# A change to a kernel

A Trainium2 kernel in raw Bass. Each change is traced through the code before it is run; then its result is given, and at the end why.

## The inputs

The reference program's inputs, by name, type and shape:

~~~text
x: float32 [8, 256, 128]
ctx_1024: float32 [8, 256, 128]
L0_attn_W_qkv: float32 [384, 128]
L0_attn_b_qkv: float32 [384]
L0_attn_W_out: float32 [128, 128]
L0_attn_b_out: float32 [128]
L0_xattn_Wq: float32 [128, 128]
L0_xattn_bq: float32 [128]
L0_xattn_Wk: float32 [128, 128]
L0_xattn_bk: float32 [128]
L0_xattn_Wv: float32 [128, 128]
L0_xattn_bv: float32 [128]
L0_ffn_scores: float32 [512, 8]
L0_ffn_expert_weights: float32 [512, 2]
L0_ffn_top_experts: int32 [512, 2]
L0_ffn_w1: float32 [128, 1024]
L0_ffn_w2: float32 [1024, 128]
L1_attn_W_qkv: float32 [384, 128]
L1_attn_b_qkv: float32 [384]
L1_xattn_Wq: float32 [128, 128]
L1_xattn_bq: float32 [128]
L1_xattn_Wk: float32 [128, 128]
L1_xattn_bk: float32 [128]
L1_xattn_Wv: float32 [128, 128]
L1_xattn_bv: float32 [128]
L1_xattn_Wo: float32 [128, 128]
L1_xattn_bo: float32 [128]
L1_ffn_routing_token: float32 [128]
L1_ffn_gamma_l: float32 [128]
L1_ffn_w1_l: float32 [64, 128]
L1_ffn_b1_l: float32 [64]
L1_ffn_w2_l: float32 [128, 64]
L1_ffn_b2_l: float32 [128]
L1_ffn_gamma_h: float32 [128]
L1_ffn_w1_h: float32 [512, 128]
L1_ffn_b1_h: float32 [512]
L1_ffn_w2_h: float32 [128, 512]
L1_ffn_b2_h: float32 [128]
~~~

## The kernel

This version passes the check below. Parts that the changes do not touch are left out, as marked.

~~~python
import concourse.bass as bass
from concourse import mybir
from contextlib import ExitStack
import numpy as np
fp32 = mybir.dt.float32
bf16 = mybir.dt.bfloat16
int32 = mybir.dt.int32
ALU = mybir.AluOpType
ACT = mybir.ActivationFunctionType
AX = mybir.AxisListType
B, S, D = 8, 256, 128
P = 128
NT = S // P
H, DH = 16, 8
# ... lines 15 to 20 stand in the diff
NG = H // G
EPS = 1e-5
L = 4
# ... lines 24 to 36 left out
FIRST = (0, B)
UP_AT = (2, 5, 8, 12, 14)
AHEAD = 2
AHEAD_C = 3
SELF = (0, 2)
def build(nc, t):
    ctx = ExitStack()
    with ctx:
        def sb(name, shape, dt=fp32):
            return ctx.enter_context(nc.sbuf_tensor(name + "_sb", shape, dt))
        def ps(name, shape, dt=fp32):
            return ctx.enter_context(nc.psum_tensor(name, shape, dt))
        def sem(name):
            return ctx.enter_context(nc.semaphore(name))
        x_all = sb("x_all", [P, B * NT, D])
        ctxT = sb("ctxT", [P, B * S])
        ident = sb("ident", [P, P])
        ident_bf = sb("ident_bf", [P, P], bf16)
# ... lines 55 to 61 stand in the diff
        rstd = sb("rstd", [P, 2, NT])
        xn = sb("xn", [P, 2, NT, D])
        xnT = sb("xnT", [P, 2, S])
        qkf = sb("qkf", [P, 2, 2, S])
        rest = sb("rest", [P, 2, S])
        parts = sb("parts", [P, 2, 2, 3, S], bf16)
        stack = sb("stack", [P, 3, 2, HP, S], bf16)
        def max_rows(s3, a):
            return stack[MAXROW::ROWS, s3, a]
        v_aug = sb("v_aug", [P, 4, NT, H, 32])
# ... lines 72 to 79 stand in the diff
        v_ctx = sb("v_ctx", [P, B, NT, D])
        v_one = sb("v_one", [P, 2, NT, D])
# ... lines 82 to 118 left out
        def row():
            first = next(rows_free)
# ... lines 121 to 141 left out
        s1_ps = [ps(f"s1_ps{i}", [P, NT, S]) for i in range(3)]
        s2_ps = [ps(f"s2_ps{i}", [P, NT, S]) for i in range(2)]
# ... lines 144 to 150 stand in the diff
        kv_psum, kv_copied, v_ctx_ready = sem("kv_psum"), sem("kv_copied"), sem("v_ctx_ready")
        ones_ready, stack_clear = sem("ones_ready"), sem("stack_clear")
        filled = [sem(f"filled{i}") for i in range(3)]
        v_aug_ready, pool_const = sem("v_aug_ready"), sem("pool_const")
        stats_ready, mv_ready, rstd_step, rstd_ready, xn_ready = (
            sem("stats_ready"), sem("mv_ready"), sem("rstd_step"), sem("rstd_ready"), sem("xn_ready"))
# ... lines 157 to 162 stand in the diff
        s2_psum, exp_ready, pv_psum, uT_ready = sem("s2_psum"), sem("exp_ready"), sem("pv_psum"), sem("uT_ready")
        u_psum, inv_ready, o_ready = sem("u_psum"), sem("inv_ready"), sem("o_ready")
        oT_psum, oT_ready, y_psum = sem("oT_psum"), sem("oT_ready"), sem("y_psum")
        biased, x_ready = sem("biased"), sem("x_ready")
        causal_step = sem("causal_step")
        sc_psum, mask_step, negmax1_ready, bias_ready, prob_ready = (
            sem("sc_psum"), sem("mask_step"), sem("negmax1_ready"), sem("bias_ready"), sem("prob_ready"))
        probT_psum, probT_ready, o1_psum, inv1_ready, x_mid = (
            sem("probT_psum"), sem("probT_ready"), sem("o1_psum"), sem("inv1_ready"), sem("x_mid"))
# ... lines 172 to 177 left out
        xr_ready, xrT_psum, xrT_ready, light_bias = sem("xr_ready"), sem("xrT_psum"), sem("xrT_ready"), sem("light_bias")
# ... lines 179 to 188 left out
        def has(n, lo):
            return lo <= n < lo + B
# ... lines 191 to 196 left out
        def v_count(n):
            return n + 1 if n < B else max(B, n + 1 - B)
        def in_middle(n):
            return B + AHEAD <= n < 3 * B + AHEAD_C
# ... lines 201 to 203 left out
        def at(lo, first, second):
            return second if lo else first
        def steps_of(lo):
            return range(-3, B) if lo == 0 else range(B - 1, 2 * B + 2)
        def item(m):
            return m if m < B else m + 2 * B
        def batch(n):
            return n % B if n < 2 * B else (n + FT // NT) % B
        def tiles(n):
            return slice(NT * batch(n), NT * batch(n) + NT)
        def last_tiles(b):
            return tiles(3 * B + b)
        def many(n):
            return n if n < B else n - 2 * B
# ... lines 218 to 223 stand in the diff
            return s1_ps[b % 2][:, 0, :].rearrange("p (t d) -> p t d", d=D)
        def light_bank(b):
# ... lines 226 to 231 stand in the diff
            eng.wait_ge(rest_ready, 2 * n + 2)
            eng.tensor_tensor(parts[:, u, :, 2, :], rest[:, :, :], parts[:, u, :, 1, :], ALU.subtract).then_inc(parts_ready, 1)
            eng.wait_ge(parts_ready, n + 1)
        @block.sync
        def _(sp):
            def load_x(c):
                tiles = slice(4 * c, 4 * c + 4)
# ... lines 239 to 245 stand in the diff
                sp.dma_start(max_rows(s3, 1), one_rows[:, :].unsqueeze(1).broadcast_to([2, HP, S])).then_inc(filled[s3], 16)
            sp.wait_ge(ones_ready, 1)
            fill_stack(0)
            load_x(1)
            sp.dma_start(w_att[:, 1:2, :, :], t["w_att"][1:2].rearrange("l w p d -> p l w d")).then_inc(w_cross_in, 16)
            def load_ctx(part):
                half = slice(part * B * S // 2, (part + 1) * B * S // 2)
                sp.dma_start(ctxT[:, half], t["ctxT"][:, half]).then_inc(ctx_in[part], 16)
# ... lines 254 to 274 left out
            def load_stack(n):
                u, s3 = n % 2, n % 3
# ... lines 277 to 295 left out
        def _(pool):
# ... lines 297 to 307 left out
            def clear_stack(s3):
                pool.memset(stack[:, s3].rearrange("p a h n -> p (a h n)").bitcast(fp32), 0.0).then_inc(stack_clear, 1)
            clear_stack(0)
            def rstd_step_(n):
                u = n % 2
                pool.wait_ge(mv_ready, NT * (n + 1))
                pool.tensor_scalar(rstd[:, u, :], mv[:, u, :, 1], EPS, None, ALU.add).then_inc(rstd_step, 1)
                pool.wait_ge(rstd_step, n + 1)
                pool.tensor_tensor(rstd[:, u, :], rstd[:, u, :], minus_half[:, 0:NT], ALU.pow).then_inc(rstd_ready, 1)
# ... lines 317 to 324 stand in the diff
            def v_ctx_bias(b):
                pool.wait_ge(kv_copied, 2 * b + 2)
                pool.tensor_tensor(v_ctx[:, b], v_ctx[:, b], b_vo[:, 1, 0:1, :].broadcast_to([P, NT, D]), ALU.add).then_inc(v_ctx_ready, 1)
            def z_norms(b):
# ... lines 329 to 332 left out
                pool.tensor_scalar(rs, var, EPS, None, ALU.add).then_inc(rn_step, 1)
# ... lines 334 to 377 left out
        def _(act):
# ... lines 379 to 384 left out
            def xnT_copy(n):
                bank = pv_ps[0] if in_middle(n) else prep_ps
                act.wait_ge(xnT_psum, n + 1)
                if n >= 2:
                    if (n - 2) // B == 1:
                        act.wait_ge(qk_psum, n - 1)
                    else:
                        act.wait_ge(v_psum, v_count(n - 2))
                act.activation(xnT[:, n % 2, :], bank[:, 0, :], ACT.Copy).then_inc(xnT_ready, 1)
            def qk_copy(n):
                act.wait_ge(qk_psum, n + 1)
                if n >= 2:
                    if B <= n - 2 < 3 * B:
                        act.wait_ge(sc_psum, n - 2 - B + 1)
                    else:
                        act.wait_ge(parts_ready, many(n - 2) + 1)
                if n == 0:
# ... lines 402 to 427 stand in the diff
            def hidden(q, f):
                c = NC * q + f
# ... lines 430 to 432 left out
                act.activation(d_hT[:, q % 2, f, :], up_bank(c), ACT.Gelu, bias=d_b1[:, f:f + 1]).then_inc(d_h_ready, 1)
            def oT_copy(n):
                act.wait_ge(oT_psum, n + 1)
                if n >= 2:
                    act.wait_ge(y_psum, n - 1)
                act.activation(oT[:, n % 2, :], out_ps[:, 0:S], ACT.Copy).then_inc(oT_ready, 1)
            def softmax_exps(n):
# ... lines 440 to 443 left out
                for k in range(NT):
                    w = P if n >= 2 * B and k == 0 else S
                    act.activation(prob[:, r % 2, k, 0:w], s1_ps[r % 2][:, k, 0:w], ACT.Exp, bias=negbias[:, r % 2, k:k + 1],
                                   scale=D ** -0.5, accum_out=den[:, r % 2, k:k + 1]).then_inc(prob_ready, 1)
# ... lines 448 to 463 left out
            for lo in MANY:
                if lo == B:
                    for i in range(B, 3 * B + 1):
                        expert = i == FFN_STEP
                        if expert:
# ... lines 469 to 475 left out
                            for n in ahead(i, 2):
                                xnT_copy(n)
                            expert_gelus(6, NF)
                        else:
# ... lines 480 to 486 stand in the diff
                                softmax_exps(i)
                            for n in ahead(i, 2):
                                xnT_copy(n)
                            if i == B:
                                oT_copy(B - 1)
                ups = 0
                kv_done = 0 if lo == 0 else B
                for i in steps_of(lo):
                    x = prepared(i, lo)
                    for h in range(H):
                        if has(i, lo):
                            exps(i, h)
                        if i == 2 * B and h in UP_AT:
                            if ups == 0:
                                act.wait_ge(d_in, 96)
# ... lines 502 to 528 stand in the diff
                act.wait_ge(shifted_ready, j + 1)
                act.activation(e_row[:, :], shifted[:, :], ACT.Exp).then_inc(e_ready, 1)
            def branch_copies(q):
                for b in (2 * q, 2 * q + 1):
                    act.wait_ge(d_y_psum, 2 * b + 1)
                    act.activation(heavy[:, NT * b:NT * b + NT, :], heavy_bank(b), ACT.Copy).then_inc(heavy_copied, 1)
                    act.wait_ge(d_y_psum, 2 * b + 2)
                    act.activation(x_all[:, last_tiles(b), :], light_bank(b), ACT.Copy).then_inc(light_done, 1)
# ... lines 537 to 549 left out
        def _(dve):
# ... lines 551 to 573 left out
            def ln_apply(n):
                u = n % 2
                dve.wait_ge(rstd_ready, n + 1)
                if n >= 2:
                    dve.wait_ge(xnT_psum, n - 1)
                for k in range(NT):
                    i = dve.tensor_scalar(xn[:, u, k, :], x_all[:, tiles(n).start + k, :], mv[:, u, k, 0:1], rstd[:, u, k:k + 1],
# ... lines 581 to 626 stand in the diff
                x2 = x_all[:, tiles(item(n)), :]
                dve.tensor_tensor(x2, out_ps[:, 0:S].rearrange("p (t d) -> p t d", d=D), x2, ALU.add).then_inc(x_ready, 1)
            def v_copy_one(n):
                r = n - B
                dve.wait_ge(v_psum, v_count(n))
                if r >= 2:
                    dve.wait_ge(o1_psum, r - 1)
                bank = pv_ps[1] if in_middle(n) else prep_ps
# ... lines 635 to 657 left out
            def residual_one(n):
                r, first = n - B, tiles(n).start
# ... lines 660 to 717 left out
            def fold_gamma():
                dve.wait_ge(d_in, 96)
                dve.tensor_scalar(d_w1[:, 0:NC - 1, :], d_w1[:, 0:NC - 1, :], gamma[:, 0:1], D ** 0.5, ALU.mult, ALU.mult).then_inc(d_folded, 1)
                dve.tensor_scalar(d_w1[:, NC - 1, :], d_w1[:, NC - 1, :], gamma[:, 1:2], D ** 0.5, ALU.mult, ALU.mult).then_inc(d_folded, 1)
                dve.memset(ones[:, :], 1.0).then_inc(s_row_ready, 1)
                dve.memset(k_inv[:, :], 1.0 / KEFF).then_inc(s_row_ready, 1)
                dve.memset(level[:, 0:1], S / KEFF * float(np.exp(LEVEL0))).then_inc(chain, 1)
            for lo in MANY:
                if lo == B:
# ... lines 727 to 737 stand in the diff
                            residual_one(i - 1)
                        if 0 < i - FFN_STEP <= FT:
                            f_residual(i - FFN_STEP - 1)
                        for n in ahead(i, 1):
# ... lines 742 to 749 stand in the diff
                            residual(B - 1)
                        if i == B + 3:
# ... lines 752 to 754 left out
                for i in steps_of(lo):
                    x = prepared(i, lo)
                    for h in range(H):
                        ln = x if lo else i + 3
                        if h == at(lo, 0, 1) and ln is not None:
                            ln_stats(ln)
                        if has(i + 1, lo):
                            row_max(i + 1, h)
                        if h == 2 and ln is not None:
# ... lines 764 to 778 stand in the diff
                            if h == 3:
                                z_norm_stats(i - 2 - B)
# ... lines 781 to 785 left out
            dve.tensor_copy(s_row[:, :], pv_ps[0][0:B, 0, :]).then_inc(s_row_ready, 1)
# ... lines 787 to 874 left out
        def _(pe):
            pe.wait_ge(pool_const, 4)
            def xn_transpose(n):
                u = n % 2
                bank = pv_ps[0] if in_middle(n) else prep_ps
                pe.wait_ge(xn_ready, n + 1)
                for k in range(NT):
                    i = pe.transpose(bank[:, 0, k * P:(k + 1) * P], xn[:, u, k, :], ident[:, :])
                i.then_inc(xnT_psum, 1)
            def qk_project(n):
                u, l = n % 2, n // B
                pe.wait_ge(xnT_ready, n + 1)
                if n == 0:
                    pe.wait_ge(w_in, 48)
                i = pe.matmul(prep_ps[:, 0, :], w_att[:, l, 0, :], xnT[:, u, :], start=True, stop=True)
                if l == 1:
                    i.then_inc(qk_psum, 1)
                    return
                pe.matmul(prep_ps[:, 1, :], w_att[:, l, 1, :], xnT[:, u, :] if l in SELF else ctxT[:, S * batch(n):S * batch(n) + S],
                          start=True, stop=True).then_inc(qk_psum, 1)
            def kv_project(b):
# ... lines 896 to 901 left out
                first = S * b
                pe.matmul(s2_ps[b % 2][:, 0, :], w_att[:, 1, 1, :], ctxT[:, first:first + S], start=True, stop=True)
                for k in range(NT):
                    i = pe.matmul(s2_ps[b % 2][:, 1, k * D:(k + 1) * D], ctxT[:, first + k * P:first + (k + 1) * P], w_att[:, 1, 2, :],
                                  start=True, stop=True)
                i.then_inc(kv_psum, 1)
            def v_project(n):
                u, l = n % 2, n // B
                bank = pv_ps[1] if in_middle(n) else prep_ps
                for k in range(NT):
# ... lines 912 to 971 stand in the diff
            def xr_transpose(b):
                pe.wait_ge(xr_ready, b + 1)
                for k in range(NT):
                    i = pe.transpose(prep_ps[:, 0, k * P:(k + 1) * P], xr[:, b % 2, k, :], ident[:, :])
                i.then_inc(xrT_psum, 1)
            def out_project(n):
                pe.wait_ge(oT_ready, n + 1)
                for k in range(NT):
                    i = pe.matmul(out_ps[:, k * D:(k + 1) * D], oT[:, n % 2, k * P:(k + 1) * P], w_att[:, item(n) // B, 3, :],
                                  start=True, stop=True)
                i.then_inc(y_psum, 1)
# ... lines 983 to 1002 left out
            def prob_transpose(n):
# ... lines 1004 to 1007 left out
                bank = s2_ps[r % 2][:, :, :].rearrange("p t q -> p (t q)")
# ... lines 1009 to 1050 left out
            for lo in MANY:
                if lo == B:
                    for i in range(B, 3 * B + 1):
                        if i == B:
                            weighted_sum(B - 1, 3)
# ... lines 1056 to 1062 stand in the diff
                        if expert:
                            expert_transpose()
# ... lines 1065 to 1071 stand in the diff
                        for n in ahead(i, 1):
                            pe.wait_ge(qk_ready, 2 * n)
                            qk_project(n)
                        if expert:
                            expert_up(4)
# ... lines 1077 to 1087 stand in the diff
                            expert_up(7)
                        if 0 < i - FFN_STEP <= FT:
# ... lines 1090 to 1092 left out
                        for n in ahead(i, 1):
                            if n >= 2 * B:
                                pe.wait_ge(v_ready, v_count(n - 1))
# ... lines 1096 to 1104 left out
                    pe.wait_ge(v_ready, v_count(3 * B + AHEAD_C - 1))
                ups = 0
                prep_free = (qk_ready, 2 * (3 * B + AHEAD_C)) if lo else None
                kv_done = 0 if lo == 0 else B
                for i in steps_of(lo):
                    x = prepared(i, lo)
                    if i == B:
# ... lines 1112 to 1127 stand in the diff
                                pe.wait_ge(xrT_ready, 2)
# ... lines 1129 to 1183 stand in the diff
                    i = pe.transpose(pv_ps[1][:, 0, k * B:(k + 1) * B], weight[:, k * P:(k + 1) * P], ident[0:B, 0:B])
                i.then_inc(w_psum, 1)
            def down(q):
                pe.wait_ge(xrT_ready, B)
# ... lines 1188 to 1211 left out
            pe.wait_ge(xrT_ready, B - 1)
            xr_transpose(B - 1)
            for q in range(5):
                if 1 <= q < 4:
                    pe.wait_ge(xrT_ready, 2 * q + 2)
                    up(q)
                if q >= 1:
                    down(q - 1)
def laid_out(i):
# ... lines 1221 to 1240 stand in the diff
    out["f_w2"] = i["L0_ffn_w2"].reshape(NF, P, D).transpose(1, 0, 2)
    out["f_ew"] = i["L0_ffn_expert_weights"].reshape(FT, P, 2).transpose(1, 0, 2)
    out["d_w1"] = np.concatenate([i["L1_ffn_w1_h"].T, pad(i["L1_ffn_w1_l"].T, 1)], 1).reshape(D, NC, P)
    out["d_w2"] = np.concatenate([i["L1_ffn_w2_h"].T, pad(i["L1_ffn_w2_l"].T, 0)], 0).reshape(NC, P, D).transpose(1, 0, 2)
    out["d_b1"] = np.concatenate([i["L1_ffn_b1_h"], pad(i["L1_ffn_b1_l"], 0)]).reshape(NC, P).T
    out["d_b2"] = np.stack([i["L1_ffn_b2_h"], i["L1_ffn_b2_l"]])
    out["gamma"] = np.stack([i["L1_ffn_gamma_h"], i["L1_ffn_gamma_l"]], -1)
# ... lines 1248 to 1259 left out
~~~

## The check

Each version is built for the chip and then run in the instruction-level simulator with its race detector on. The run must end, and the outputs must be finite and agree with the reference within bounds. A version can fail by a data race, a semaphore race, a deadlock, NaN or inf, wrong values, a read of memory that it has not written, or a refusal by the build. The simulator fills memory that was never written with NaN and refuses most reads of bytes that still belong to an earlier tile.

## Change 1, to the kernel above

~~~diff
--- before.py
+++ after.py
@@ -15,6 +15,7 @@
 HP = H // 2
 ROWS = P // 2
 MAXROW = ROWS - 2
+UW = DH + 1
 TERMS = ((0, 0), (0, 1), (0, 2), (1, 0), (1, 1), (2, 0))
 STACKED = 16 * 2 * len(TERMS)
 G = 4
@@ -55,7 +56,8 @@
         minus_half = sb("minus_half", [P, FT])
         one_rows = sb("one_rows", [2, S], bf16)
         w_att = sb("w_att", [P, L, 4, D])
-        b_qk = sb("b_qk", [P, L, 2])
+        b_qkv = sb("b_qkv", [P, L, 3])
+        bv_cols = sb("bv_cols", [P, 2, P])
         b_vo = sb("b_vo", [P, L, 2, D])
         stats = sb("stats", [P, 2, NT, 6])
         mv = sb("mv", [P, 2, NT, 2])
@@ -72,8 +74,8 @@
         negmax = sb("negmax", [P, 2, NT, H], bf16)
         maxrow = sb("maxrow", [DH, 2, 2, S], bf16)
         probT = sb("probT", [P, 8, NT, S])
-        uT = sb("uT", [P, 2, NG, S])
-        den_inv = sb("den_inv", [P, NT, H])
+        uT = sb("uT", [P, 2, 2, S])
+        den_inv = sb("den_inv", [P, H, 2])
         o_tok = sb("o_tok", [P, 2, NT, D])
         oT = sb("oT", [P, 2, S])
         k_ctx = sb("k_ctx", [P, B * S])
@@ -144,7 +146,7 @@
         pv_ps = [ps("pv_ps", [P, 2, S]), s1_ps[2]]
         prep_ps = ps("prep_ps", [P, 2, S])
         out_ps = ps("out_ps", [P, 512])
-        prep_bf = prep_ps[:, :, :].bitcast(bf16)
+        maxT_bank = (out_ps[:, S:2 * S].bitcast(bf16)[0:DH, 0:S], prep_ps[:, 1, :].bitcast(bf16)[0:DH, 0:S])
         x_in = [sem(f"x_in{i}") for i in range(4)]
         w_in, w_cross_in, w_rest_in = sem("w_in"), sem("w_cross_in"), sem("w_rest_in")
         ctx_in = [sem(f"ctx_in{i}") for i in range(2)]
@@ -157,6 +159,7 @@
         xnT_psum, xnT_ready, qk_psum, qk_ready = sem("xnT_psum"), sem("xnT_ready"), sem("qk_psum"), sem("qk_ready")
         part1_ready, rest_ready, parts_ready = sem("part1_ready"), sem("rest_ready"), sem("parts_ready")
         v_psum, v_ready = sem("v_psum"), sem("v_ready")
+        bv_ready, fold_psum, bias_folded = sem("bv_ready"), sem("fold_psum"), sem("bias_folded")
         stacked = [sem(f"stacked{i}") for i in range(3)]
         s1_psum, max_ready, maxT_psum, maxT_ready = sem("s1_psum"), sem("max_ready"), sem("maxT_psum"), sem("maxT_ready")
         max_in = [[sem(f"max_in{i}{hf}") for hf in range(2)] for i in range(3)]
@@ -218,6 +221,8 @@
         out_ps2 = out_ps[:, :].rearrange("p (t q) -> p t q", q=S)
         def max_column(h):
             return h // 8 * 8 + h % 2 * 4 + h // 2 % 4
+        def max_head(h):
+            return h ^ 1
         def up_bank(c):
             return (s1_ps if c < NC else s2_ps)[c % 2][:, :, :].rearrange("p t q -> p (t q)")
         def heavy_bank(b):
@@ -226,6 +231,10 @@
             return (prep_ps, out_ps2)[b % 2][:, 0, :].rearrange("p (t d) -> p t d", d=D)
         def split(eng, m):
             n, u = m, m % 2
+            eng.wait_ge(qk_ready, 2 * item(m) + 2)
+            if m >= 2:
+                eng.wait_ge(stacked[(m - 2) % 3], STACKED * ((m - 2) // 3 + 1))
+            eng.tensor_copy(parts[:, u, :, 0, :], qkf[:, u]).then_inc(part1_ready, 1)
             eng.wait_ge(part1_ready, n + 1)
             eng.tensor_tensor(rest[:, :, :], qkf[:, u], parts[:, u, :, 0, :], ALU.subtract).then_inc(rest_ready, 1)
             eng.tensor_tensor(parts[:, u, :, 1, :], qkf[:, u], parts[:, u, :, 0, :], ALU.subtract).then_inc(rest_ready, 1)
@@ -239,7 +248,7 @@
                 sp.dma_start(x_all[:, tiles, :], t["x"].rearrange("b (t p) d -> p (b t) d", p=P)[:, tiles, :]).then_inc(x_in[c], 16)
             load_x(0)
             sp.dma_start(w_att[:, 0:1, :, :], t["w_att"][0:1].rearrange("l w p d -> p l w d")).then_inc(w_in, 16)
-            sp.dma_start(b_qk[:, :, :], t["b_qk"]).then_inc(w_in, 16)
+            sp.dma_start(b_qkv[:, :, :], t["b_qkv"]).then_inc(w_in, 16)
             sp.dma_start(b_vo[:, :, :, :].rearrange("p l w d -> p (l w d)"), t["b_vo"].rearrange("l w d -> (l w d)").partition_broadcast(P)).then_inc(w_in, 16)
             def fill_stack(s3):
                 sp.wait_ge(stack_clear, s3 + 1)
@@ -317,8 +326,7 @@
             def add_bias(m):
                 n = item(m)
                 l = n // B
-                if m == 0:
-                    pool.wait_ge(w_in, 48)
+                pool.wait_ge(bias_folded, 1 if l == 0 else 2)
                 pool.wait_ge(xn_ready, n + 1)
                 x2 = x_all[:, tiles(n), :]
                 pool.tensor_tensor(x2, x2, b_vo[:, l, 1:2, :].broadcast_to([P, NT, D]), ALU.add).then_inc(biased, 1)
@@ -402,26 +410,40 @@
                     act.wait_ge(w_in, 48)
                 for a in range(1 if n // B == 1 else 2):
                     act.activation(qkf[:, n % 2, a, :], prep_ps[:, a, :], ACT.Identity,
-                                   bias=b_qk[:, n // B, a:a + 1]).then_inc(qk_ready, 2 if n // B == 1 else 1)
+                                   bias=b_qkv[:, n // B, a:a + 1]).then_inc(qk_ready, 2 if n // B == 1 else 1)
             def kv_copy(b):
                 act.wait_ge(kv_psum, b + 1)
                 act.activation(k_ctx[:, S * b:S * b + S], s2_ps[b % 2][:, 0, :], ACT.Identity,
-                               bias=b_qk[:, 1, 1:2]).then_inc(kv_copied, 1)
+                               bias=b_qkv[:, 1, 1:2]).then_inc(kv_copied, 1)
                 act.activation(v_ctx[:, b].rearrange("p t d -> p (t d)"), s2_ps[b % 2][:, 1, :], ACT.Copy).then_inc(kv_copied, 1)
             def max_copy(n, hf):
                 act.wait_ge(maxT_psum, 2 * n + hf + 1)
                 if n >= 2:
                     act.wait_ge(max_in[(n - 2) % 3][hf], 16 * ((n - 2) // 3 + 1))
-                act.activation(maxrow[:, n % 2, hf, :], prep_bf[0:8, 0, 0:S], ACT.Copy).then_inc(maxT_ready, 1)
+                act.activation(maxrow[:, n % 2, hf, :], maxT_bank[hf], ACT.Copy).then_inc(maxT_ready, 1)
             def place_max(n, hf):
                 u, s3 = n % 2, n % 3
                 act.wait_ge(maxT_ready, 2 * n + hf + 1)
                 act.dma_start(max_rows(s3, 0)[:, HP // 2 * hf:HP // 2 * (hf + 1), :], maxrow[:, u, hf, :]).then_inc(max_in[s3][hf], 16)
-            def u_copy(n, gb):
-                act.wait_ge(pv_psum, NG * n + 2 * gb + 2)
+            def u_copy(n):
+                act.wait_ge(pv_psum, NG * n + NG)
                 if n >= 2:
-                    act.wait_ge(u_psum, 2 * (n - 1))
-                act.activation(uT[:, n % 2, 2 * gb:2 * gb + 2, :], pv_ps[0][:, :, :], ACT.Copy).then_inc(uT_ready, 1)
+                    act.wait_ge(u_psum, n - 1)
+                act.activation(uT[:, n % 2], pv_ps[0][:, :, :], ACT.Copy).then_inc(uT_ready, 1)
+            def v_copy(m):
+                n = item(m)
+                act.wait_ge(v_psum, v_count(n))
+                if m in (0, 2):
+                    act.wait_ge(v_aug_ready, m + 2)
+                if m >= 4:
+                    act.wait_ge(pv_psum, NG * (m - 3))
+                act.activation(v_aug[:, m % 4, :, :, 0:DH].rearrange("p t h d -> p (t h) d"),
+                               prep_ps[:, 0, :].rearrange("p (h d) -> p h d", d=DH), ACT.Copy).then_inc(v_ready, 1)
+            def value_biases():
+                act.wait_ge(pool_const, 4)
+                act.wait_ge(w_in, 48)
+                for e, l in enumerate((0, 3)):
+                    act.activation(bv_cols[:, e, :], ident[:, :], ACT.Identity, bias=b_qkv[:, l, 2:3], scale=0.0).then_inc(bv_ready, 1)
             def xrT_copy(b):
                 act.wait_ge(xrT_psum, b + 1)
                 act.activation(xrT[:, S * b:S * b + S], prep_ps[:, 0, :], ACT.Copy).then_inc(xrT_ready, 1)
@@ -480,7 +502,7 @@
                             if B <= i - 1 < 3 * B:
                                 probT_copy(i - 1)
                             if i == B:
-                                u_copy(B - 1, 1)
+                                u_copy(B - 1)
                             for n in ahead(i, 1):
                                 qk_copy(n)
                             if i < 3 * B:
@@ -502,27 +524,33 @@
                                 act.wait_ge(s2_psum, 2 * H * B)
                             hidden(0, ups)
                             ups += 1
-                        if h == 3 and has(i, lo):
-                            max_copy(i, 1)
-                        if h == 4 and has(i, lo):
-                            place_max(i, 1)
-                        if h == 1 and has(i - 1, lo):
-                            u_copy(i - 1, 1)
-                        if h == 3 and x is not None:
-                            xnT_copy(x)
+                        if h == 3:
+                            if has(i, lo):
+                                if x is not None:
+                                    act.wait_ge(xnT_psum, x + 1)
+                                max_copy(i, 1)
+                                place_max(i, 1)
+                            if x is not None:
+                                xnT_copy(x)
+                            if has(i - 1, lo):
+                                u_copy(i - 1)
                         if h in KV_AT.get(i, ()):
                             kv_copy(kv_done)
                             kv_done += 1
                         if h == 7 and x is not None:
                             qk_copy(x)
-                        if h == 10 and has(i, lo):
-                            u_copy(i, 0)
-                        if h == 11 and has(i + 1, lo):
-                            max_copy(i + 1, 0)
-                        if h == 12 and has(i + 1, lo):
-                            place_max(i + 1, 0)
-                        if h == 11 and has(i - 1, lo):
-                            oT_copy(i - 1)
+                        if (i, h) == (-3, 7):
+                            value_biases()
+                        if h == 11:
+                            if has(i + 1, lo):
+                                if has(i - 1, lo):
+                                    act.wait_ge(oT_psum, i)
+                                max_copy(i + 1, 0)
+                                place_max(i + 1, 0)
+                            if has(i - 1, lo):
+                                oT_copy(i - 1)
+                            if x is not None and has(i + 3, lo):
+                                v_copy(i + 3)
                         if h == 0 and lo == B and has(i - 3, lo):
                             xrT_copy(i - 3 - B)
             def shift_exp(j):
@@ -581,46 +609,35 @@
                                           ALU.subtract, ALU.mult)
                     if k == NT - 1:
                         i.then_inc(xn_ready, 1)
-            def part1(m):
-                u = m % 2
-                dve.wait_ge(qk_ready, 2 * item(m) + 2)
-                if m >= 2:
-                    dve.wait_ge(stacked[(m - 2) % 3], STACKED * ((m - 2) // 3 + 1))
-                dve.tensor_copy(parts[:, u, :, 0, :], qkf[:, u]).then_inc(part1_ready, 1)
-                if m in FIRST:
-                    split(dve, m)
-            def v_copy(m):
+            def v_copy_ahead(m):
                 n = item(m)
                 dve.wait_ge(v_psum, v_count(n))
-                if m == 0:
-                    dve.wait_ge(w_in, 48)
-                if m in (0, 2):
-                    dve.wait_ge(v_aug_ready, m + 2)
-                if m >= 4:
-                    dve.wait_ge(pv_psum, NG * (m - 3))
-                bank = pv_ps[1] if in_middle(n) else prep_ps
-                for k in range(NT):
-                    i = dve.tensor_tensor(v_aug[:, m % 4, k, :, 0:DH], bank[:, 0, k * D:(k + 1) * D].rearrange("p (h d) -> p h d", d=DH),
-                                          b_vo[:, n // B, 0, :].rearrange("p (h d) -> p h d", d=DH), ALU.add)
-                    if k == NT - 1:
-                        i.then_inc(v_ready, 1)
+                dve.wait_ge(pv_psum, NG * (m - 3))
+                dve.tensor_copy(v_aug[:, m % 4, :, :, 0:DH].rearrange("p t h d -> p (t h) d"),
+                                pv_ps[1][:, 0, :].rearrange("p (h d) -> p h d", d=DH)).then_inc(v_ready, 1)
+            def fold_bias(e):
+                bank = (out_ps[:, 0:D], prep_ps[:, 0, 0:D])[e]
+                dve.wait_ge(fold_psum, e + 1)
+                b_out = b_vo[:, (0, 3)[e], 1, :]
+                dve.tensor_tensor(b_out, bank, b_out, ALU.add).then_inc(bias_folded, 1)
             def row_max(n, h):
                 c = H * n + h
                 dve.wait_ge(s1_psum, c + 1)
                 if h == 0 and n >= 2:
                     dve.wait_ge(maxT_psum, 2 * (n - 1))
-                dve.tensor_reduce(negmax[:, n % 2, :, max_column(h)], s1_ps[c % 3][:, :, :], axis=AX.X, op=ALU.max,
+                dve.tensor_reduce(negmax[:, n % 2, :, max_column(max_head(h))], s1_ps[c % 3][:, :, :], axis=AX.X, op=ALU.max,
                                   negate=True).then_inc(max_ready, 1)
-            def normalise(n, k):
+            def normalise(n):
                 u = n % 2
-                dve.wait_ge(u_psum, 2 * n + k + 1)
-                if n >= 2 and k == 0:
+                dve.wait_ge(u_psum, n + 1)
+                if n >= 2:
                     dve.wait_ge(oT_psum, n - 1)
-                u4 = out_ps[:, :].rearrange("p (h d) -> p h d", d=32)
-                dve.reciprocal(den_inv[:, k, :], u4[:, :, DH]).then_inc(inv_ready, 1)
-                dve.wait_ge(inv_ready, 2 * n + k + 1)
-                dve.tensor_tensor(o_tok[:, u, k, :].rearrange("p (h d) -> p h d", d=DH), u4[:, :, 0:DH],
-                                  den_inv[:, k, :].unsqueeze(2).broadcast_to([P, H, DH]), ALU.mult).then_inc(o_ready, 1)
+                strips = out_ps[:, :].rearrange("p (j e) -> p j e", e=32)
+                dve.reciprocal(den_inv[:, :, :], strips[:, :, DH:2 * UW:UW]).then_inc(inv_ready, 1)
+                dve.wait_ge(inv_ready, n + 1)
+                dve.tensor_tensor(o_tok[:, u].rearrange("p t (j s d) -> p (t j) s d", s=2, d=DH),
+                                  strips[:, :, 0:2 * UW].rearrange("p j (s e) -> p j s e", e=UW)[:, :, :, 0:DH],
+                                  den_inv[:, :, :].unsqueeze(3).broadcast_to([P, H, 2, DH]), ALU.mult).then_inc(o_ready, 1)
             def residual(n):
                 dve.wait_ge(y_psum, n + 1)
                 dve.wait_ge(biased, n + 1)
@@ -727,11 +744,9 @@
                     fold_gamma()
                     for i in range(B, 3 * B + 1):
                         if i == B:
-                            normalise(B - 1, 0)
+                            normalise(B - 1)
                         if B <= i < 3 * B:
                             softmax_bias(i)
-                        if i == B:
-                            normalise(B - 1, 1)
                         for n in ahead(i, 3):
                             ln_stats(n)
                         if B <= i - 1 < 3 * B:
@@ -742,8 +757,9 @@
                             if 2 * B <= n < 3 * B:
                                 v_copy_one(n)
                             elif n >= 3 * B:
-                                part1(many(n))
-                                v_copy(many(n))
+                                if many(n) in FIRST:
+                                    split(dve, many(n))
+                                v_copy_ahead(many(n))
                         for n in ahead(i, 3):
                             ln_apply(n)
                         if i == B:
@@ -764,15 +780,13 @@
                             ln_apply(ln)
                         if h == 3 and i == -3:
                             prepare_v_aug(slice(2, 4), 2)
-                        if h == 4 and has(i - 1, lo):
-                            normalise(i - 1, 0)
                         if h == 7 and has(i - 1, lo):
-                            normalise(i - 1, 1)
-                        if h == at(lo, 9, 8) and x is not None and has(i + 3, lo):
-                            part1(i + 3)
-                        if h == 14 and x is not None:
-                            if has(i + 3, lo):
-                                v_copy(i + 3)
+                            normalise(i - 1)
+                        if (i, h) == (-3, 9):
+                            split(dve, 0)
+                            fold_bias(0)
+                        if (i, h) == (B - 1, 9) and lo == 0:
+                            fold_bias(1)
                         if h == 15 and has(i - 1, lo):
                             residual(i - 1)
                         if lo == B and has(i - 2, lo):
@@ -912,60 +926,74 @@
                     src = xnT[:, u, k * P:(k + 1) * P] if l in SELF else ctxT[:, S * batch(n) + k * P:S * batch(n) + (k + 1) * P]
                     i = pe.matmul(bank[:, 0, k * D:(k + 1) * D], src, w_att[:, l, 2, :], start=True, stop=True)
                 i.then_inc(v_psum, 1)
-            def scores_for_max(n, hp):
-                c, s3 = H * n + 2 * hp, n % 3
-                if hp == 0:
-                    pe.wait_ge(stacked[s3], STACKED * (n // 3 + 1))
-                    if n < 3:
-                        pe.wait_ge(filled[s3], 16)
-                if c >= 2:
-                    pe.wait_ge(max_ready, c - 1)
-                for k in range(NT):
-                    for p in range(2):
-                        rows = slice(ROWS * p, ROWS * p + MAXROW)
-                        i = pe.matmul(s1_ps[(c + p) % 3][:, k, :], stack[rows, s3, 0, hp, k * P:(k + 1) * P], stack[rows, s3, 1, hp, :],
-                                      start=True, stop=True)
-                        if k == NT - 1:
-                            i.then_inc(s1_psum, 1)
+            def fold_matmul(e):
+                bank = (out_ps[:, 0:D], prep_ps[:, 0, 0:D])[e]
+                pe.wait_ge(bv_ready, 2)
+                pe.matmul(bank, bv_cols[:, e, :], w_att[:, (0, 3)[e], 3, :], start=True, stop=True).then_inc(fold_psum, 1)
             def max_transpose(n, hf):
                 pe.wait_ge(max_ready, H * n + 8 * hf + 8)
                 for k in range(NT):
-                    i = pe.transpose(prep_bf[0:8, 0, k * P:(k + 1) * P], negmax[:, n % 2, k, 8 * hf:8 * hf + 8], ident_bf[:, :])
+                    i = pe.transpose(maxT_bank[hf][:, k * P:(k + 1) * P], negmax[:, n % 2, k, 8 * hf:8 * hf + 8], ident_bf[:, :])
                 i.then_inc(maxT_psum, 1)
-            def scores(n, h):
+            def scores(n, h, k):
                 c, s3 = H * n + h, n % 3
-                if h % 8 == 0:
-                    pe.wait_ge(max_in[s3][h // 8], 16 * (n // 3 + 1))
-                if c >= 2:
-                    pe.wait_ge(exp_ready, c - 1)
                 rows = slice(ROWS * (h % 2), ROWS * (h % 2) + MAXROW + 1)
-                for k in range(NT):
-                    i = pe.matmul(s2_ps[c % 2][:, k, :], stack[rows, s3, 1, h // 2, k * P:(k + 1) * P], stack[rows, s3, 0, h // 2, :],
-                                  start=True, stop=True)
-                i.then_inc(s2_psum, 1)
+                i = pe.matmul(s2_ps[c % 2][:, k, :], stack[rows, s3, 1, h // 2, k * P:(k + 1) * P], stack[rows, s3, 0, h // 2, :],
+                              start=True, stop=True)
+                if k == NT - 1:
+                    i.then_inc(s2_psum, 1)
+            def scores_for_max(n, h, k):
+                c, s3 = H * n + h, n % 3
+                p, hp = max_head(h) % 2, h // 2
+                rows = slice(ROWS * p, ROWS * p + MAXROW)
+                i = pe.matmul(s1_ps[c % 3][:, k, :], stack[rows, s3, 0, hp, k * P:(k + 1) * P], stack[rows, s3, 1, hp, :],
+                              start=True, stop=True)
+                if k == NT - 1:
+                    i.then_inc(s1_psum, 1)
+            def both_scores(n, h, second, first):
+                c, d = H * n + h, H * (n + 1) + h
+                if second:
+                    if h % 8 == 0:
+                        pe.wait_ge(max_in[n % 3][h // 8], 16 * (n // 3 + 1))
+                    if c >= 2:
+                        pe.wait_ge(exp_ready, c - 1)
+                if first:
+                    if h == 0:
+                        pe.wait_ge(stacked[(n + 1) % 3], STACKED * ((n + 1) // 3 + 1))
+                        if n + 1 < 3:
+                            pe.wait_ge(filled[n + 1], 16)
+                    if d >= 3:
+                        pe.wait_ge(max_ready, d - 2)
+                for k in range(NT):
+                    if second:
+                        scores(n, h, k)
+                    if first:
+                        scores_for_max(n + 1, h, k)
             def weighted_sum(n, g):
                 pe.wait_ge(exp_ready, H * n + G * (g + 1))
                 if g == 0:
                     pe.wait_ge(v_ready, v_count(item(n)))
-                if g % 2 == 0 and n + g >= 1:
-                    pe.wait_ge(uT_ready, 2 * n + g // 2)
-                for k in range(NT):
-                    for j in range(G):
-                        i = pe.matmul(pv_ps[0][32 * j:32 * j + 32, g % 2, :], v_aug[:, n % 4, k, G * g + j, :],
-                                      probT[:, (G * g + j) % 8, k, :], start=(k == 0), stop=(k == NT - 1))
+                    if n >= 1:
+                        pe.wait_ge(uT_ready, n)
+                v_cols = v_aug[:, n % 4].rearrange("p t h e -> p t (h e)")
+                for k in range(NT):
+                    for q in range(G):
+                        h, j = G * g + q, q ^ (g % 2)
+                        first = 32 * h - UW * (q % 2)
+                        i = pe.matmul(pv_ps[0][32 * j:32 * j + 32, g // 2, :], v_cols[:, k, first:first + 32], probT[:, h % 8, k, :],
+                                      start=(g % 2 == 0 and k == 0), stop=(g % 2 == 1 and k == NT - 1))
                 i.then_inc(pv_psum, 1)
-            def u_transpose(n, k):
-                if k == 0:
-                    pe.wait_ge(uT_ready, 2 * n + 2)
-                    if n >= 1:
-                        pe.wait_ge(x_ready, n)
-                else:
-                    pe.wait_ge(o_ready, 2 * n + 1)
-                for g in range(NG):
-                    i = pe.transpose(out_ps[:, g * P:(g + 1) * P], uT[:, n % 2, g, k * P:(k + 1) * P], ident[:, :])
+            def u_transpose(n):
+                pe.wait_ge(uT_ready, n + 1)
+                if n >= 1:
+                    pe.wait_ge(x_ready, n)
+                for k in range(NT):
+                    for hf in range(2):
+                        c = (2 * k + hf) * P
+                        i = pe.transpose(out_ps[:, c:c + P], uT[:, n % 2, hf, k * P:(k + 1) * P], ident[:, :])
                 i.then_inc(u_psum, 1)
             def o_transpose(n):
-                pe.wait_ge(o_ready, 2 * n + 2)
+                pe.wait_ge(o_ready, n + 1)
                 for k in range(NT):
                     i = pe.transpose(out_ps[:, k * P:(k + 1) * P], o_tok[:, n % 2, k, :], ident[:, :])
                 i.then_inc(oT_psum, 1)
@@ -1056,7 +1084,6 @@
                             pe.wait_ge(max_ready, H * B)
                         expert = i == FFN_STEP
                         if i == B + 1:
-                            pe.wait_ge(uT_ready, 2 * B)
                             pe.wait_ge(x_ready, B)
                         if B <= i < 3 * B:
                             scores_one(i)
@@ -1065,7 +1092,7 @@
                             expert_up(0)
                             expert_up(1)
                         if i == B:
-                            u_transpose(B - 1, 0)
+                            u_transpose(B - 1)
                         if expert:
                             expert_up(2)
                             expert_up(3)
@@ -1077,11 +1104,8 @@
                             expert_up(5)
                         for n in ahead(i, 2):
                             pe.wait_ge(xnT_ready, n)
-                            if i == B:
-                                pe.wait_ge(uT_ready, 2 * B - 1)
                             xn_transpose(n)
                         if i == B:
-                            u_transpose(B - 1, 1)
                             pe.wait_ge(exp_ready, H * B)
                         if expert:
                             expert_up(6)
@@ -1112,16 +1136,14 @@
                         pe.wait_ge(probT_ready, 2 * B)
                         pe.wait_ge(xnT_ready, 3 * B + AHEAD_C)
                         pe.wait_ge(v_ready, v_count(3 * B + AHEAD_C - 1))
+                    if lo and i == B - 1:
                         pe.wait_ge(x_mid, 2 * B)
                     if x == B:
                         pe.wait_ge(w_rest_in, 16)
                     for h in range(H):
                         if (i, h) == (0, 0):
                             pe.wait_ge(kv_copied, 2 * B)
-                        if has(i, lo):
-                            scores(i, h)
-                        if has(i + 1, lo) and h % 2 == 0:
-                            scores_for_max(i + 1, h // 2)
+                        both_scores(i, h, has(i, lo), has(i + 1, lo))
                         if i == 2 * B and h in UP_AT:
                             if ups == 0:
                                 pe.wait_ge(d_folded, 2)
@@ -1129,55 +1151,70 @@
                                 pe.wait_ge(max_ready, 2 * H * B)
                             up(0, [ups])
                             ups += 1
-                        if h == 1 and has(i - 1, lo):
-                            weighted_sum(i - 1, 3)
-                        if h == 3 and has(i, lo):
-                            if prep_free:
-                                pe.wait_ge(*prep_free)
-                            max_transpose(i, 1)
-                            prep_free = (maxT_ready, 2 * i + 2)
-                        if h == 3 and has(i - 1, lo):
-                            u_transpose(i - 1, 0)
-                        if h == 4 and x is not None:
-                            if prep_free:
-                                pe.wait_ge(*prep_free)
-                            xn_transpose(x)
-                            prep_free = (xnT_ready, x + 1)
-                        if h % G == 1 and h >= G and has(i, lo):
-                            weighted_sum(i, h // G - 1)
-                        if h == 6 and has(i - 1, lo):
-                            u_transpose(i - 1, 1)
-                        if h == 7 and x is not None:
-                            qk_project(x)
-                            prep_free = (qk_ready, 2 * (x + 1))
-                        if h == 11 and has(i - 1, lo):
-                            o_transpose(i - 1)
-                        if h == 10 and has(i + 1, lo):
-                            if prep_free:
-                                pe.wait_ge(*prep_free)
-                            max_transpose(i + 1, 0)
-                            prep_free = (maxT_ready, 2 * (i + 1) + 1)
                         if h in KV_AT.get(i, ()):
                             kv_project(kv_done)
                             kv_done += 1
-                        if h == 14 and x is not None and x // B != 1:
-                            if prep_free:
+                        if h == 3:
+                            if prep_free and (has(i, lo) or x is not None):
                                 pe.wait_ge(*prep_free)
-                            v_project(x)
-                            prep_free = (v_ready, v_count(x))
-                        if h == 15 and has(i - 1, lo):
-                            out_project(i - 1)
-                        if h == 15 and lo == B and has(i - 2, lo) and i - 2 < lo + B - 1:
-                            if prep_free:
+                            if has(i, lo):
+                                max_transpose(i, 1)
+                                prep_free = (maxT_ready, 2 * i + 2)
+                            if x is not None:
+                                xn_transpose(x)
+                            if has(i - 1, lo):
+                                weighted_sum(i - 1, 3)
+                        if h == 7:
+                            if has(i - 1, lo):
+                                u_transpose(i - 1)
+                            if x is not None:
+                                if prep_free:
+                                    pe.wait_ge(*prep_free)
+                                qk_project(x)
+                                prep_free = (qk_ready, 2 * (x + 1))
+                            if i == -3:
+                                fold_matmul(0)
+                            if lo == 0 and i == B - 1:
                                 pe.wait_ge(*prep_free)
-                            xr_transpose(i - 2 - B)
-                            prep_free = (xrT_ready, i - 2 - B + 1)
+                                fold_matmul(1)
+                                prep_free = (bias_folded, 2)
+                            if has(i, lo):
+                                weighted_sum(i, 0)
+                        if h == 11:
+                            if has(i + 1, lo):
+                                if has(i, lo):
+                                    pe.wait_ge(maxT_ready, 2 * i + 1)
+                                if i == -1:
+                                    pe.wait_ge(bias_folded, 1)
+                                if has(i - 1, lo):
+                                    pe.wait_ge(o_ready, i)
+                                max_transpose(i + 1, 0)
+                            if has(i - 1, lo):
+                                o_transpose(i - 1)
+                            if x is not None and x // B != 1:
+                                pe.wait_ge(*prep_free)
+                                v_project(x)
+                                prep_free = (v_ready, v_count(x))
+                            if has(i, lo):
+                                weighted_sum(i, 1)
+                        if h == 15:
+                            if has(i - 1, lo):
+                                if has(i + 1, lo):
+                                    pe.wait_ge(maxT_ready, 2 * (i + 1) + 1)
+                                out_project(i - 1)
+                            if lo == B and has(i - 2, lo) and i - 2 < lo + B - 1:
+                                if prep_free:
+                                    pe.wait_ge(*prep_free)
+                                xr_transpose(i - 2 - B)
+                                prep_free = (xrT_ready, i - 2 - B + 1)
+                            if has(i, lo):
+                                weighted_sum(i, 2)
             pe.wait_ge(x_ready, 2 * B)
             pe.wait_ge(v_ready, v_count(4 * B - 1))
             pe.wait_ge(maxT_ready, 4 * B)
             pe.wait_ge(max_ready, 2 * H * B)
             pe.wait_ge(exp_ready, 2 * H * B)
-            pe.wait_ge(uT_ready, 4 * B)
+            pe.wait_ge(uT_ready, 2 * B)
             def weight_transpose():
                 pe.wait_ge(weight_ready, 1)
                 for k in range(NT):
@@ -1221,20 +1258,22 @@
     def pad(a, axis):
         return np.concatenate([a, np.zeros(a.shape[:axis] + (P - a.shape[axis],) + a.shape[axis + 1:], a.dtype)], axis)
     perm = np.arange(D).reshape(HP, 2, DH).transpose(1, 2, 0).reshape(-1)
+    o_order = np.array([[(4 * (2 * hf + ((j & 1) ^ s)) + (j ^ (j & 1) ^ s)) * DH + d for s in range(2) for d in range(DH)]
+                        for hf in range(2) for j in range(G)]).reshape(-1)
     wqkv = i["L0_attn_W_qkv"].T
     bqkv = i["L0_attn_b_qkv"]
     out = {"x": i["x"], "ctxT": i["ctx_1024"].reshape(B * S, D).T}
     none, nob = np.zeros((D, D), np.float32), np.zeros(D, np.float32)
     w3, b3 = i["L1_attn_W_qkv"].T, i["L1_attn_b_qkv"]
     out["w_att"] = np.stack([
-        np.stack([wqkv[:, 0:D][:, perm], wqkv[:, D:2 * D][:, perm], wqkv[:, 2 * D:], i["L0_attn_W_out"].T]),
+        np.stack([wqkv[:, 0:D][:, perm], wqkv[:, D:2 * D][:, perm], wqkv[:, 2 * D:], i["L0_attn_W_out"].T[o_order]]),
         np.stack([i["L0_xattn_Wq"], i["L0_xattn_Wk"], i["L0_xattn_Wv"], none]),
         np.stack([w3[:, 0:D], w3[:, D:2 * D], w3[:, 2 * D:], none]),
-        np.stack([i["L1_xattn_Wq"][:, perm], i["L1_xattn_Wk"][:, perm], i["L1_xattn_Wv"], i["L1_xattn_Wo"]])])
-    out["b_qk"] = np.stack([np.stack([bqkv[0:D][perm], bqkv[D:2 * D][perm]], -1),
-                            np.stack([i["L0_xattn_bq"], i["L0_xattn_bk"]], -1),
-                            np.stack([b3[0:D], b3[D:2 * D]], -1),
-                            np.stack([i["L1_xattn_bq"][perm], i["L1_xattn_bk"][perm]], -1)], 1)
+        np.stack([i["L1_xattn_Wq"][:, perm], i["L1_xattn_Wk"][:, perm], i["L1_xattn_Wv"], i["L1_xattn_Wo"][o_order]])])
+    out["b_qkv"] = np.stack([np.stack([bqkv[0:D][perm], bqkv[D:2 * D][perm], bqkv[2 * D:][o_order]], -1),
+                            np.stack([i["L0_xattn_bq"], i["L0_xattn_bk"], nob], -1),
+                            np.stack([b3[0:D], b3[D:2 * D], nob], -1),
+                            np.stack([i["L1_xattn_bq"][perm], i["L1_xattn_bk"][perm], i["L1_xattn_bv"][o_order]], -1)], 1)
     out["b_vo"] = np.stack([np.stack([bqkv[2 * D:], i["L0_attn_b_out"]]), np.stack([i["L0_xattn_bv"], nob]),
                             np.stack([b3[2 * D:], nob]), np.stack([i["L1_xattn_bv"], i["L1_xattn_bo"]])])
     out["f_w1"] = i["L0_ffn_w1"].reshape(D, NF, P)
~~~

### Trace

1. Hunks in order.
 - Constants: `UW = 9`.
 - SBUF: `b_qkv`, `bv_cols` (+1 KiB), `uT` halved, `den_inv` reshaped.
 - PSUM views: `maxT_bank` puts the hf 0 maxima in `out_ps` columns 256 on and the hf 1 maxima in `prep_ps[:, 1]`.
 - Semaphores: `bv_ready`, `fold_psum`, `bias_folded`.
 - `max_head`; `split` absorbs `part1`; the `b_qkv` load; `add_bias` waits on `bias_folded`.
 - ACT: one `u_copy` per batch, `v_copy`, `value_biases`, new slots in the step.
 - DVE: `v_copy_ahead`, `fold_bias`, one `normalise`.
 - PE: `fold_matmul`, `both_scores`, packed `weighted_sum`, one `u_transpose`, a new schedule.
 - Host: `o_order` permutes the W_out rows and the value bias.

2. Do packed heads mix? `first = 32 * h - UW * (q % 2)`.
 - g=0, q=0: columns 0..31, head 0 on rows 0..8 of strip 0.
 - g=0, q=1: columns 23..54, so rows 0..8 take slot 0's columns 23..31 and rows 9..17 take head 1.
 - g=1, q=1 (h=5): j=0, first=151, head 5 on rows 9..17 of strip 0. g=1, q=0 (h=4): j=1, rows 0..8.
 - Last, h=15: first=471, end 503 of 512.
 - The result needs columns 9..31 of each slot to be zero. `prepare_v_aug` is left out; its two increments per call (`m + 2` at m=0 and 2) fit a zero fill and a ones write, but the body is unseen.

3. Do the accumulation bits survive? `start=(g % 2 == 0 and k == 0)` clears the bank in one quadrant. For g=0 the four starts hit four different quadrants, and g=1 adds on the same columns 0..255. g=2 starts in the same bank after pair 0 is complete. By the Trainium skill's PSUM page only bits are cleared, so columns 0..255 keep their data. No other matmul uses `pv_ps[0]` between h=7 and h=11. Closed.

4. Does the host order match? `strips` has 16 entries, (2k+hf)*4+j. Columns 8 and 17 are the denominators, and `[P, 16, 2]` equals `den_inv`. `o_order` for j=0, s=1 gives g=2hf+1, q=1, which is head 5 at hf=0; j=1, s=0 gives head 4; j=1, s=1 gives head 1. All agree with step 2. W_out and the bias use the same order, so the product is unchanged.

5. Is the folded bias right and ready? `scale=0.0` with the bias column makes every column of `bv_cols` equal bv, so the matmul gives bv·W_out on every partition. ACT waits `w_in` 48 and `pool_const` 4, then `bv_ready` 2, `fold_psum`, `bias_folded` form a chain that also covers DVE's read of `b_vo`. At i=-3 PE issues `qk_project(0)` and then the fold, ACT does `qk_copy(0)` and then `value_biases`: no cycle. `max_transpose(0,0)` waits `bias_folded` 1 before touching `out_ps`. Fold 1 at i=7 reads `prep_ps`; the middle's projections come after `u_transpose(7)`, which waits `x_ready` 7, and `residual(6)` at h=15 follows `fold_bias(1)` at h=9. w_att layer 3 is behind `w_rest_in`, waited at x == B (i=5).

6. Maxima. Does the third s1 slot get overwritten? Head slot d uses `s1_ps[d % 3]` and waits `max_ready` d-2: d=3 waits 1, d=17 waits 15. Exactly the reader of d-3. `max_head` swaps pairs inside each eight, and both the rows and `max_column` use it.

7. Do ACT and PE collide in a bank?
 - h=3: ACT waits `xnT_psum` x+1 before `max_copy(i,1)`, so the transpose into `prep_ps[:,0]` has ended; `qk_project` then waits `maxT_ready` 2i+2 and `xnT_ready`.
 - h=11: PE waits `o_ready` i, ACT waits `oT_psum` i before `max_copy(i+1,0)`, and `out_project` waits `maxT_ready` 2i+3.
 - i=0 has no `out_project`; `u_transpose(0)` at i=1, h=7 follows PE's wait on `max_in[1][0]` at h=0, whose DMA was issued after the copy.
 - i=7 of the second pass: `x_mid` 16 is now waited there, before `out_ps` is written.

8. Deadlock over `probT`? `exps` is left out; reuse of slot 0 at h=8 would need `weighted_sum(i,0)`, now at PE h=7, which needs only exps up to 3. The sum for g=3 is at next h=3, after exps 15 and before exps 4. `u_copy(i-1)` at ACT h=3 feeds `uT_ready`, needed at PE h=7. No cycle in the printed lines.

9. `v_copy` on ACT: m=4 waits `pv_psum` 4, the whole of batch 0. m=0 waits `v_aug_ready` 2 and m=2 waits 4. Counts of `v_ready`: 8 ACT, 8 `v_copy_one`, 3 ahead, then m=11 (n=27) reaches 20, equal to `v_count(27)`. PE's waits on each previous `v_ready` order the two incrementing engines. Source `[P, 32, 8]` and destination `(t h) d` match.

10. `part1_ready` is now raised by DVE for m=0 and 8 and by Pool otherwise. Can Pool's `split(1)` meet DVE's `split(0)` on `rest`? `qk_ready` 4 needs `xn_ready` 2, from `ln_apply(1)`, which DVE issues after `split(0)` has waited `parts_ready` 1. Closed. For m=8 and 9, `qk_ready` 52 does not visibly depend on DVE's `split(8)`: `v_project(25)` waits `v_ready` for n=24, but after `qk_project(25)`. Pool's surrounding lines and `ahead` are left out, so an ordering may stand there; this stays open as a possible, not certain, race.

11. Removed waits in the middle: `uT_ready` 2B and 2B-1 guarded `pv_ps[0]`. `u_transpose(B-1)` now waits `uT_ready` B and comes before the `xn_transpose` calls. At the tail `uT_ready` 2B equals 16 copies. Both close.

12. Weighing: layout, bits, banks and counts agree. The riskiest new access is the max transpose in `out_ps`, closed by `o_ready`, `oT_psum` and `maxT_ready`. The handover of `rest` from m=8 to m=9 is the remaining doubt, and would show as a race. The forecast is a pass.

Verdict before the run: it passes the check (chance of passing: 66 in 100).

### Result

The version failed with a semaphore race.

~~~text
SemaphoreRace: Pool (I-552) increments semaphore 128:part1_ready from 9 to 10 and is not ordered after DVE (I-3201)'s wait for it >= 9, which can be met by DVE (I-3199) (incremented it to 9) and also by this update: on hardware the wait may pass after either.
~~~

## Trying a fix

Step 10 left this open: DVE's `split(8)` waits `part1_ready` >= 9 while Pool's `split(9)` raises it from 9 to 10. Moving `part1` into `split` removed DVE's ordering. Pool must wait for `split(8)` to finish; the same wait suits batch 1.

~~~diff
--- before.py
+++ after.py
@@ -233,4 +233,6 @@
             n, u = m, m % 2
             eng.wait_ge(qk_ready, 2 * item(m) + 2)
+            if m - 1 in FIRST:
+                eng.wait_ge(parts_ready, m)
             if m >= 2:
                 eng.wait_ge(stacked[(m - 2) % 3], STACKED * ((m - 2) // 3 + 1))
~~~

`parts_ready` 9 follows DVE's waits on `part1_ready` and `rest_ready`, so Pool's later increments and its write of `rest` are ordered. Its `parts_ready` increment to 10 follows the increment to 9 that DVE's wait counts. The old kernel also held Pool's `split(9)` behind DVE's `split(8)`, through `part1(9)`, so a new deadlock is unlikely. No space is added. The main risk is a second fault later in the run, where much is unprinted. Chance of passing: 80 in 100.

The patched version passed the check.

The run confirms that the semaphore race is gone and that no other fault shows in this check; the patched version was not run on a chip. The patch cures the fault. Pool's copy for m=9 can no longer overlap the end of DVE's `split(8)`. The wait for m=1 was not tested alone, and step 10 had already found that handover ordered.

## Why change 1 failed

An increment that can meet a `>=` wait in place of one that the wait counted must be ordered after that wait or after the increments it counted. Before the change, DVE alone raised `part1_ready`, with Pool's `split` waiting for it, and that protected the handover.

A chip can be harmed: if Pool's increment comes first, DVE may read `parts` before its own copy has landed, and the Trainium skill's VectorE page reports stale data in a same-engine read-after-write between two consecutive DVE instructions with no semaphore between them. Pool may also write `rest`, which has no u index, while `split(8)` uses it.

The trace in hindsight. Step 10 reached the right place and the right pair, m=8 and m=9, and computed `qk_ready` 52 correctly. It then left the matter as "a possible, not certain, race", and step 12 forecast a pass. It treated the doubt mainly as a handover of `rest`, without asking which increment could meet DVE's wait for `part1_ready`.

The step allowed that some further ordering might stand in left-out lines. The printed code showed what had been lost: in the passing kernel DVE issued `part1(9)` after `split(8)`, and Pool's `split(9)` touched `rest` only after that count. The new `split` had no wait naming m-1. The closure for m=1 rested on `ln_apply(1)` coming after `split(dve, 0)`; for m=9 the step itself found no such link, and a checker that reports missing order does not need the bad order to be certain.

Step 2 asked for more zeros than the result needs. `normalise` reads only rows 0..17 of each strip, so it is columns 9..17 and 23..31 of the even heads' slots that have to be zero, the others being finite. This did not affect the outcome.

To carry over. When a change moves a semaphore's increment so that two engines share the count, check at each handover that the next engine's increment is ordered after the previous engine's wait, or after the increments which that wait counts. Check separately that the next engine's writes to shared bytes are ordered after the previous engine's last use of them.
